# A change to a kernel

A Trainium2 kernel in raw Bass. Each change is traced through the code before it is run; then its result is given, and at the end why.

## The inputs

From the reference program:

~~~python
kernel_name = 'mk_gnn_resnorm_d2_gnn_r8_460da1'
~~~

The reference program's inputs, by name, type and shape:

~~~text
x: float32 [12500, 64]
src: int32 [400000]
dst: int32 [400000]
edge_attr_3: float32 [400000, 3]
L0_gnn_g: float32 [64, 192]
L0_gnn_mu: float32 [3, 3]
L0_gnn_sigma: float32 [3, 3]
L0_gnn_root_w: float32 [64, 64]
L0_gnn_bias: float32 [64]
L1_gnn_W_self1: float32 [64, 64]
L1_gnn_W_neigh1: float32 [64, 64]
L1_gnn_b1: float32 [64]
L1_gnn_W_self2: float32 [64, 64]
L1_gnn_W_neigh2: float32 [64, 64]
L1_gnn_b2: float32 [64]
~~~

## The kernel

This version passes the check below. Parts that the changes do not touch are left out, as marked.

~~~python
from contextlib import ExitStack
import concourse.bass as bass
from concourse import mybir
F32 = mybir.dt.float32
I32 = mybir.dt.int32
F16 = mybir.dt.float16
BF16 = mybir.dt.bfloat16
ALU = mybir.AluOpType
ACT = mybir.ActivationFunctionType
AX_X = mybir.AxisListType.X
P = 128
D = 64
K = 3
# ... lines 14 to 16 left out
NT = 98
KB = 32
W = 4
JW = P // W
NU = JW // 2
RU = 4
U = 4
CB = KB // U
HB = NT // 2
HP = NT + 1
GW = NT * W
CW = HP * W
NW = NT * JW
AW = K * D + 1
TW = 3 * D
PK = 4096
DT = 2
T4 = 16
# ... lines 35 to 40 stand in the diff
TW_ = T_X + 2 * JW + 2
LW = JW // 2
BIG = float(1 << 23)
PIECES = 14
PARTS = ((0, 26), (26, 24), (50, 24), (74, 24))
def gnn_kernel(nc, x, src, dst, attr, g, mu, sigma, root_w, bias, w_self1, w_neigh1, b1,
# ... lines 47 to 49 left out
    NB = NT * KB
    GE = KB * P
# ... lines 52 to 62 left out
    with ExitStack() as ctx:
        def sb(name, shape, dt=F32):
            return ctx.enter_context(nc.sbuf_tensor(name, shape, dt))
        def sem(name):
            return ctx.enter_context(nc.semaphore(name))
        rA = sb("rA", [P, NT * AW])
# ... lines 69 to 88 stand in the diff
        sq_nat = rA[0:NT, A * GE:(A + 1) * GE]
        wst = rA[:, 0:K * NB].rearrange("p (k b) -> p k b", k=K)
        w_nat = rB[0:NT, 0:K * GE].rearrange("p (k e) -> p k e", k=K)
# ... lines 92 to 95 left out
        src_st = rE[:, 0:NB].bitcast(I32)
        src_nat = rE[0:NT, o_src:o_src + GE]
        hi_st = rE[:, o_src:o_src + NB].bitcast(I32)
        dst_nat = rE[0:NT, o_dst:o_dst + GE]
        hit_t = rE[0:NT, o_dst:o_dst + KB * NT].rearrange("p (k t) -> p k t", t=NT)
        hit_j = rE[0:NT, o_dst + KB * NT:o_dst + KB * NT + KB * JW].rearrange("p (k j) -> p k j", j=JW)
        sel = rE[0:NT, o_dst:o_dst + JW * JW].rearrange("p (e j) -> p e j", j=JW)
        sel2 = rE[0:NT, o_dst + JW * JW:o_dst + 2 * JW * JW].rearrange("p (e j) -> p e j", j=JW)
        o = o_dst + KB * (NT + JW)
        tabf, rank = rE[:, o:o + TW_], rE[:, o + TW_:o + TW_ + JW]
        o += TW_ + JW
        hist = rE[:, o:o + 2 * JW].rearrange("p (c j) -> p c j", c=2)
        tb = rE[:, o + 2 * JW:o + 8 * JW].rearrange("p (k j) -> p k j", j=JW)
        o += 8 * JW
# ... lines 110 to 116 stand in the diff
        ring = rA[:, 0:2 * NT * P // 2].bitcast(BF16).rearrange("p (s h n) -> p s h n", s=2, n=P)
        x_all = rE[:, 600:600 + NT * D].rearrange("p (t d) -> p t d", d=D)
        o = 600 + NT * D
        cat0 = rE[:, o:o + 2048].rearrange("p (s t c) -> p s t c", s=2, t=4)
# ... lines 121 to 127 stand in the diff
        catT = gcol[:, 256:256 + 2 * P].rearrange("p (s c) -> p s c", s=2)
        tot = gcol[:, 512:512 + 2 * D].rearrange("p (s d) -> p s d", s=2)
# ... lines 130 to 138 left out
        cols = sb("cols", [P, 2, 4, KB])
# ... lines 140 to 148 left out
        iota = sb("iota", [P, P])
# ... lines 150 to 154 left out
        tile128 = sb("tile128", [P, NT])
# ... lines 156 to 162 left out
        zero = sb("zero", [P, 2 * P], BF16)
        local = sb("local", [P, CB])
# ... lines 165 to 174 left out
        sca = sb("sca", [P, 2, KB])
        scb = sb("scb", [P, 2, KB])
# ... lines 177 to 179 left out
        wi = sb("wi", [P, 2, KB], I32)
        wf = sb("wf", [P, 2, KB])
        cf = sb("cf", [P, 2, U])
        ci = sb("ci", [P, 2, U], I32)
        both, behind2, merged_i, parts_i, parts = sca, bmx, winw, wi, wf
        win_p = bmn
# ... lines 186 to 192 stand in the diff
        s_pre = sem("s_pre")
        s_wt = sem("s_wt")
# ... lines 195 to 215 left out
        s_tick = [sem(f"s_tick{k}") for k in range(5)]
        a_idx = [sem(f"a_idx{s}") for s in range(2)]
# ... lines 218 to 226 stand in the diff
        a_list = sem("a_list")
        a_hand = sem("a_hand")
# ... lines 229 to 231 left out
        a_evac = sem("a_evac")
# ... lines 233 to 237 left out
        x_add = sem("x_add")
        f_dig = sem("f_dig")
        f_st = [sem(f"f_st{k}") for k in range(len(PARTS))]
        f_step = sem("f_step")
# ... lines 242 to 258 left out
        dn = [{k: sem(f"d{n}_{k}") for k in ("sum", "cat", "tr", "ca", "mm", "post", "sd", "out0", "out1", "T")}
# ... lines 260 to 267 left out
        def evacuate(eng, n, done):
# ... lines 269 to 272 left out
            (eng.copy if eng is nc.scalar else eng.tensor_copy)(o, i).then_inc(done, 1)
# ... lines 274 to 282 left out
        NORM = ((11, 0, 28), (18, 28, 56), (25, 56, 84), (27, 84, NT))
# ... lines 284 to 288 left out
        def _(sp):
# ... lines 290 to 353 left out
            for part, (base, n) in enumerate(PARTS):
                end = part == len(PARTS) - 1
# ... lines 356 to 373 left out
            for part, (base, n) in enumerate(PARTS):
                sp.reg_mov(sent[part], 1)
                with sp.Fori(0, tiles[n], 1) as c:
# ... lines 377 to 380 left out
                    sp.sem_inc(s_tick[4], 1)
# ... lines 382 to 390 left out
            for part in range(len(PARTS)):
                sp.wait_ge(f_st[part], sp.snap(sent[part], min_val=1, max_val=1 << 24))
                sp.sem_inc(s_tick[4], 1)
# ... lines 394 to 412 left out
        def _(pool):
            pool.iota(iota[:], [[1, P]], base=0, channel_multiplier=0, allow_small_or_imprecise_dtypes=True).then_inc(s_const, 1)
            pool.wait_ge(s_const, 1)
            pool.iota(pidx[:], [[1, 1]], base=0, channel_multiplier=1, allow_small_or_imprecise_dtypes=True).then_inc(s_const, 1)
            pool.wait_ge(s_const, 2)
            pool.iota(iperm[:], [[1, NT], [NT, W]], base=0, channel_multiplier=0, allow_small_or_imprecise_dtypes=True).then_inc(s_const, 1)
            pool.wait_ge(s_const, 3)
            pool.iota(tile128[:], [[P, NT]], base=0, channel_multiplier=0, allow_small_or_imprecise_dtypes=True).then_inc(s_const, 1)
            pool.wait_ge(s_const, 4)
            pool.iota(tile_g[:], [[-GW * JW, NT]], base=0, channel_multiplier=0, allow_small_or_imprecise_dtypes=True).then_inc(s_const, 1)
            pool.wait_ge(s_const, 5)
# ... lines 424 to 435 stand in the diff
                                out=gath[:, s, u * CB + b, :], out_offset=None, in_=x,
                                in_offset=bass.IndirectOffsetOnAxis(ap=idx[:, s, u * CB + b:u * CB + b + 1], axis=0),
                            ).then_inc(a_g[s][u], 16)
        @block.scalar
        def _(act):
# ... lines 441 to 454 left out
            for j in range(K * A):
# ... lines 456 to 459 left out
            act.wait_ge(s_sq, 2 * K * A)
            for k in range(K):
                act.activation(w_nat[:, k, :], w_nat[:, k, :], ACT.Exp).then_inc(s_nat[2 + k], 1)
            for n in range(2 * QUADS, FIELDS * QUADS):
# ... lines 464 to 477 stand in the diff
                for u in range(U):
                    ahead = u < U - 1 or not last
# ... lines 480 to 492 stand in the diff
                        act.copy(stage[:, s, :, j * 2 * W:(j + 1) * 2 * W].rearrange("p h (w n) -> p w h n", w=2),
                                 pu[j % 3][:, :, 0:CW].rearrange("p w (h n) -> p w h n", n=W)).then_inc(a_evac, 1)
                        if ahead:
                            rows(s2, u2, jj)
# ... lines 497 to 502 stand in the diff
                for s in range(2):
# ... lines 504 to 506 left out
            def deviation_of(b, lo, hi):
                act.wait_ge(e_st, b + 1)
                act.activation(stat[:, 2, lo:hi], stat[:, 1, lo:hi], ACT.Sqrt, bias=eps_t[:], scale=1.0 / D).then_inc(e_sd, 1)
            def rows_of(c):
                s, n = c % 2, min(4, NT - 4 * c)
                act.copy(cat0[:, s, 0:n, K * D:2 * P], x_all[:, 4 * c:4 * c + n, :]).then_inc(e_xc, 1)
# ... lines 513 to 516 left out
            for c in range(25):
# ... lines 518 to 521 left out
                for h in range(2):
                    ins = act.copy(catT0[:, s, h, 0:n, :], pb[2 * s + h][:, 0:n * P].rearrange("p (t q) -> p t q", q=P))
                ins.then_inc(e_ca, 1)
# ... lines 525 to 536 left out
            for n in range(2):
# ... lines 538 to 541 left out
                def transposed(t, s):
                    act.wait_ge(m["tr"], t + 3)
                    act.wait_ge(m["mm"], t + 1)
                    act.copy(catT[:, s, :], pb[2 + s][:, 0:P]).then_inc(m["ca"], 1)
# ... lines 546 to 565 left out
        def _(pe):
# ... lines 567 to 590 left out
            for c in range(2):
                pe.wait_ge(s_hit, c + 1)
                for k in range(KB):
                    t = pe.matmul(pb[6 + c][0:NT, 0:JW], hit_t[:, k, :], hit_j[:, k, :], start=(k == 0), stop=(k == KB - 1))
                t.then_inc(s_hist, 1)
            pe.wait_ge(s_pre_t, 1)
            pe.matmul(pb[5][0:NT, 0:2], tri[0:NT, :], top[0:NT, :], start=True, stop=True).then_inc(s_tile, 1)
            pe.wait_ge(s_same, 1)
            pe.matmul(pb[4][0:NT, 256:257], ones_t, same_p[:, 0:1], start=True, stop=True).then_inc(s_same, 1)
# ... lines 600 to 602 left out
            pe.wait_ge(s_evv, done_dve(FIELDS * QUADS - 1))
            pe.wait_ge(s_tabw, 1)
# ... lines 605 to 618 stand in the diff
            def part_of(word, c, size, top):
                v = pe.snap(word, min_val=0, max_val=(1 << 24) - 1)
                return pe.snap(v // size if c else v % size, min_val=1, max_val=top)
            def pairs(bank, many, slot, before):
                ins = pe.matmul(bank[:, 0:1], zero[:, 0:P], zero[:, 0:1], start=True, stop=False, skip_group_check=True)
                if before is not None:
                    ins.then_inc(before, 1)
                with pe.Fori(0, many, 1):
                    q = pe.snap(xr, min_val=1, max_val=1 << 24)
                    r = slot(q)
                    pe.wait_ge(x_rdy, q)
                    for b in range(2):
                        ins = pe.matmul(bank[:, 0:CW], lo1h[:, bass.ds(r, 1), :, b].rearrange("p o c -> p (o c)"),
                                        comp[:, bass.ds(r, 1), b, :].rearrange("p o c -> p (o c)"), start=False, stop=False,
                                        skip_group_check=True)
                    ins.then_inc(x_used, 1)
# ... lines 635 to 641 stand in the diff
                    pe.wait_ge(a_col, 32 * t + 33)
# ... lines 643 to 662 stand in the diff
                elif n >= 3:
                    pe.wait_ge(a_evac, t * NU + n)
            def unit(t, n, pairs_w):
                evacuated(t, n)
                pe.wait_ge(a_pair, t * NU + (n + 1))
                for w in range(2):
                    if pairs_w == 0:
                        r = 2 * n % (2 * RU)
                        ins = pe.matmul(pu[n % 3][:, w, 0:CW], lo_flat[:, r, w, :], comp[:, r, w, :], start=True, stop=True)
                        if n % (NU // U) == 2 and w == 0:
                            ins.then_inc(a_chunk, 1)
                    for p in range(pairs_w):
                        r = ((2 * n + w) * pairs_w + p) % (2 * RU)
                        for b in range(2):
                            ins = pe.matmul(pu[n % 3][:, w, 0:CW], lo1h[:, r, :, b], comp[:, r, b, :],
                                            start=(p == b == 0), stop=(p == pairs_w - 1 and b == 1))
                            if n % (NU // U) == 2 and w == p == b == 0:
                                ins.then_inc(a_chunk, 1)
                ins.then_inc(a_used, 1)
            def next_of(t):
                return pe.snap((t + 1) % 2, min_val=0, max_val=1)
            def first_tile(t):
                s = pe.snap(t % 2, min_val=0, max_val=1)
                pe.wait_ge(a_col, 32 * t + 33)
                pe.sem_inc(s_tick[0], 1)
                for u in range(U):
                    if u % 2 == 0:
                        pe.load(many_w, tab[0:1, bass.ds(s * TW_ + (T_X + u // 2 * LW), LW)])
                    for n in range(u * NU // U, (u + 1) * NU // U):
                        evacuated(t, n)
                        pe.sem_inc(s_tick[0], 1)
# ... lines 694 to 698 left out
                        if n % (NU // U) == 1:
# ... lines 700 to 706 left out
                pe.sem_inc(a_list, 1)
            def tile_counts(t, pairs_w, late=True):
# ... lines 709 to 714 stand in the diff
                        if n % (NU // U) == 1:
                            chunk(t, s, u)
                pe.reg_mov(xw, words[T_X - T_TILES])
                pe.reg_mov(xn, words[T_XT - T_TILES])
            with pe.Fori(0, DT, 1) as i:
                first_tile(i)
            tile_counts(DT, 2, late=False)
            with pe.Fori(0, T4 - DT - 1, 1) as i:
                tile_counts(i + (DT + 1), 2)
            with pe.Fori(0, TM - T4, 1) as i:
                tile_counts(i + T4, 1)
# ... lines 726 to 731 stand in the diff
            pe.wait_ge(s_cfg, 5)
            planes = pe.value_load(cfg[0:1, 2:3], min_val=1, max_val=3)
            wins = pe.value_load(cfg[0:1, 3:4], min_val=1, max_val=JW)
            tiles = {n: pe.value_load(cfg[0:1, f:f + 1], min_val=1, max_val=n) for n, f in FIX.items()}
            fixed = pe.alloc_register("fixed")
            pe.reg_mov(fixed, 16)
            for part, (base, n) in enumerate(PARTS):
                with pe.Fori(0, tiles[n], 1):
                    pe.wait_ge(f_tab, pe.snap(fixed, min_val=16, max_val=16 * NT + 16))
                    pe.sem_inc(s_tick[0], 1)
# ... lines 742 to 751 left out
            def turned(c):
# ... lines 753 to 757 left out
                for h in range(2):
                    for t in range(n):
                        ins = pe.transpose(pb[2 * s + h][:, t * P:(t + 1) * P], cat0[:, s, t, h * P:(h + 1) * P], ident[:])
                ins.then_inc(e_tr, 1)
            def weighted(c):
# ... lines 763 to 766 left out
                for t in range(n):
                    for h in range(2):
                        ins = pe.matmul(pb[6 + s][:, t * D:(t + 1) * D], catT0[:, s, h, t, :], w0[:, h, :],
                                        start=(h == 0), stop=(h == 1))
                ins.then_inc(e_mm, 1)
# ... lines 772 to 780 left out
            for n in range(2):
# ... lines 782 to 788 left out
                def dense(t, s):
                    pe.wait_ge(m["sum"], t + 1)
                    pe.matmul(pb[s][:, 0:1], zero[:, 0:P], zero[:, 0:1], start=True, stop=False, skip_group_check=True)
                    with pe.Fori(0, planes, 1):
                        v = pe.snap(ready[s], min_val=16, max_val=1 << 24)
                        for h in range(2):
                            pe.wait_ge(d_ld[s][h], v)
                            for k in range(HB):
                                hi = h * HB + k
                                ins = pe.matmul(pb[s][:, 0:TW], ring[:, s, hi, :], table[:, hi].rearrange("p c d -> p (c d)"),
# ... lines 799 to 821 left out
        def _(dve):
# ... lines 823 to 899 left out
            for c in range(2):
                ins = V.tensor_scalar(inner[0:NT, c, :], inner[0:NT, c, :], top[0:NT, c:c + 1], None, ALU.max)
# ... lines 902 to 932 left out
            for c in range(2):
                V.tensor_copy(sca[0:NT, c, :], pb[6 + c][0:NT, 0:JW])
                ins = V.tensor_copy(hist[0:NT, c, :], pb[6 + c][0:NT, 0:JW])
# ... lines 936 to 950 left out
            for c in range(2):
                ins = V.tensor_scalar(upto[:, c, :], upto[:, c, :], pb[5][0:NT, c:c + 1], None, ALU.add)
            link(ins)
            first, pairs, flag, at, code, rest = [tb[0:NT, k, :] for k in range(6)]
# ... lines 955 to 1008 left out
            V.tensor_copy(iota_h[:], iota[:])
            V.tensor_scalar(win_p[:], iota[:, 0:JW], float(GW * P), None, ALU.mult)
            V.memset(comp[:].rearrange("p r b c -> p (r b) c")[:, :, GW:CW], 1.0)
            V.memset(gr[:], -1.0e6)
            V.memset(lr[:], -1.0)
            V.memset(wgath[:, :, :, K * D:AW], 1.0).then_inc(a_ones, 1)
            V.memset(bound[:], 0.0)
            dve.wait_ge(s_outw, 16 * K)
            dve.wait_ge(s_eva, done_act(FIELDS * QUADS - 1))
# ... lines 1018 to 1040 stand in the diff
                                locol[:, bass.ds(b, 2)][:, None, :].broadcast_to([P, P, 2]), ALU.is_equal)
                for h in range(2):
                    out_c = comp[:, r, h, 0:GW] if one else comp[:, bass.ds(r, 1), h, 0:GW].rearrange("p o c -> p (o c)")
                    if isinstance(base, float):
                        ins = V.tensor_scalar(out_c, iperm[:], base, gcol[:, bass.ds(b + h, 1)], ALU.add, ALU.is_equal)
                    else:
                        ins = V.tensor_scalar(out_c, iperm[:], gcol[:, bass.ds(b + h, 1)], base, ALU.subtract, ALU.is_equal)
                return ins
            def ones_at(r, j, at, even):
                V.tensor_tensor(lo1h[:, r], iota_2[:], lr[:, None, bass.ds(even, 2)].broadcast_to([P, P, 2]), ALU.is_equal)
                for h in range(2):
                    ins = V.tensor_scalar(comp[:, r, h, 0:GW], iperm[:], float(GW * j), gr[:, bass.ds(at + h, 1)],
# ... lines 1053 to 1064 left out
            def rest_used():
                dve.wait_ge(x_used, dve.snap(xr, min_val=1, max_val=1 << 24) + (2 * RU - 1))
            words = [dve.alloc_register(f"word{k}") for k in range(T_X + 2)]
# ... lines 1068 to 1072 left out
            def words_of(t, s):
                dve.wait_ge(a_col, t * 32 + 33)
# ... lines 1075 to 1100 stand in the diff
            def at_hand(t, pairs_w):
                dve.wait_ge(a_pair, t * NU)
# ... lines 1103 to 1109 left out
            def merge(t):
                dve.wait_ge(a_col, t * 32 + 33)
                dve.sem_inc(s_tick[3], 1)
# ... lines 1113 to 1118 left out
                V.tensor_scalar(gr[:, 0:AT1], gcol[:, bass.ds(b0, AT1)], tile_base(t), float(P), ALU.add, ALU.mult).then_inc(a_mrg, 1)
# ... lines 1120 to 1122 left out
                for j in range(JW):
# ... lines 1124 to 1126 left out
                    ins = V.tensor_copy(both[:, :, j], gr[:, bass.ds(at, 2)])
                ins.then_inc(a_mrg, 1)
                step(3)
                V.tensor_tensor(both[:], both[:], win_p[:, None, :].broadcast_to([P, 2, JW]), ALU.subtract).then_inc(a_mrg, 1)
                step(4)
                V.tensor_scalar(behind2[:], both[:, 0, :], 0.0, BIG, ALU.is_lt, ALU.mult).then_inc(a_mrg, 1)
# ... lines 1133 to 1140 left out
            def merged_counts(t, last=False):
                s = slot_of(t)
                dve.wait_ge(a_pair, t * NU)
# ... lines 1144 to 1146 left out
                for u in range(U):
                    for n in range(u * NU // U, (u + 1) * NU // U):
                        dve.wait_ge(a_used, t * NU + (n + 1))
                        r = 2 * n % (2 * RU)
                        for w in range(2):
                            j = 2 * n + w
                            V.tensor_scalar(lo_flat[:, r, w, :], iota_h[:], parts[:, 1, j:j + 1], None, ALU.is_equal)
                            ins = V.tensor_scalar(comp[:, r, w, 0:GW], iperm[:], parts[:, 0, j:j + 1], None, ALU.is_equal)
                        ins.then_inc(a_pair, 1)
# ... lines 1156 to 1165 left out
            def base_of(t):
                V.tensor_scalar(wbase[:], win_g[:], tile_base(t), None, ALU.add).then_inc(a_base, 1)
                dve.wait_ge(a_base, t + 1)
                dve.sem_inc(s_tick[3], 1)
# ... lines 1170 to 1172 left out
            def first_tile(t):
# ... lines 1174 to 1186 left out
                dve.wait_ge(a_evac, t * NU + (NU + 2))
                dve.sem_inc(s_tick[3], 1)
                bound_of(t, s)
            def listed(t, s):
                with dve.Fori(0, dve.snap(xn, min_val=1, max_val=JW), 1) as e:
                    v = dve.snap(xw[0], min_val=JW, max_val=(1 << 24) - 1)
                    j = dve.snap(v % JW, min_val=0, max_val=JW - 1)
                    b0, many = dve.snap(xw[1], min_val=0, max_val=NB), dve.snap(v // JW, min_val=1, max_val=NB // 2)
                    dve.wait_ge(a_used, t * NU + (NU + RU))
                    dve.sem_inc(s_tick[3], 1)
                    rest_of(b0, many, wbase[:, bass.ds(j, 1)])
                    dve.load(xw, tab[0:1, bass.ds(s * TW_ + e * 2 + (T_X + 2), 2)])
# ... lines 1199 to 1205 stand in the diff
            def tile_counts(t, pairs_w, late=True):
                s = slot_of(t)
                words_of(t, s)
                at_hand(t, pairs_w)
                if not late:
                    base_of(t)
                for u in range(U):
                    for n in range(u * NU // U, (u + 1) * NU // U):
                        dve.wait_ge(a_used, t * NU + (n + 1 + RU - RU // pairs_w))
                        for w in range(2):
# ... lines 1216 to 1221 left out
                            for p in range(pairs_w):
                                ins = ones_at((j * pairs_w + p) % (2 * RU), j, at + 2 * p, even + 2 * p)
                        ins.then_inc(a_pair, 1)
# ... lines 1225 to 1234 left out
            dve.wait_ge(x_used, dve.snap(xr, min_val=1, max_val=1 << 24) + (2 * RU - 1))
            dve.sem_inc(a_pair, DT * NU)
# ... lines 1237 to 1239 left out
            dve.wait_ge(a_used, T4 * NU + RU)
            for _ in range(22):
                dve.sem_inc(s_tick[3], 1)
            with dve.Fori(0, TM - T4, 1) as i:
                tile_counts(i + T4, 1)
            dve.wait_ge(a_pair, TM * NU)
            merge(TM)
            for _ in range(1):
                dve.sem_inc(s_tick[3], 1)
            with dve.Fori(0, NT - 1 - TM, 1) as i:
# ... lines 1250 to 1256 stand in the diff
            V.tensor_copy(bound[:, 0:1], stat[:, 0, 0:1]).then_inc(s_bound, 1)
            dve.wait_ge(s_bound, 2)
            link(V.tensor_reduce(stat[0:1, 0, 0:1], pb[5][0:1, 0:P], AX_X, ALU.max))
            link(V.tensor_scalar(stat[0:1, 0, 0:1], stat[0:1, 0, 0:1], 256.0, None, ALU.is_ge))
            for f, n in [(f, n) for n, f in FIX.items()] + [(2, 3), (3, JW), (4, PIECES)]:
                V.tensor_scalar(cfg[0:1, f:f + 1], stat[0:1, 0, 0:1], float(n - 1), 1.0, ALU.mult, ALU.add).then_inc(s_cfg, 1)
# ... lines 1263 to 1274 left out
            for part, (base, n) in enumerate(PARTS):
                dve.sem_inc(f_st[part], 1)
                dve.reg_mov(sent, 1)
                with dve.Fori(0, tiles[n], 1) as c:
# ... lines 1279 to 1281 left out
                    dve.sem_inc(s_tick[3], 1)
                    dve.wait_ge(f_tab, dve.snap(fixed, min_val=16, max_val=16 * NT + 16))
                    dve.sem_inc(s_tick[3], 1)
                    with dve.Fori(0, wins, 1) as cw:
# ... lines 1286 to 1290 left out
                        V.tensor_tensor(fbase[:], tile_g[:, bass.ds(v, 1)], win_g[:, bass.ds(w, 1)], ALU.add).then_inc(f_step, 1)
                        dve.wait_ge(f_step, q)
# ... lines 1293 to 1301 stand in the diff
                        V.tensor_copy(digits[0], left).then_inc(f_step, 1)
                        dve.wait_ge(f_step, q + 3)
                        V.tensor_tensor(digits[1], left, digits[0], ALU.subtract).then_inc(x_add, 1)
                        dve.reg_add(xk, xk, 1)
                        dve.reg_add(step, step, 4)
                        dve.wait_ge(x_add, dve.snap(xk, min_val=1, max_val=1 << 24))
                        dve.sem_inc(s_tick[3], 1)
                    dve.sem_inc(f_dig, 1)
                    dve.reg_add(fixed, fixed, 16)
# ... lines 1311 to 1313 left out
                dve.sem_inc(s_tick[3], 1)
# ... lines 1315 to 1320 left out
            def scale(c, s, n):
                if c >= 2:
                    dve.wait_ge(e_tr, c - 1)
                V.tensor_tensor(cat0[:, s, 0:n, 0:K * D], acc[:, 4 * c:4 * c + n, 0:K * D],
                                rcnt[:, 4 * c:4 * c + n, None].broadcast_to([P, n, K * D]), ALU.mult).then_inc(e_cat, 1)
            def biased(c, s, n):
                dve.wait_ge(e_mm, c + 1)
                V.tensor_tensor(z0[:, s, 0:n, :], pb[6 + s][:, 0:n * D].rearrange("p (t d) -> p t d", d=D),
                                bias_t[:, 0:1, :].broadcast_to([P, n, D]), ALU.add).then_inc(e_z, 1)
            def residual(c, s, n):
                dve.wait_ge(e_y, c + 1)
                V.tensor_tensor(acc[:, 4 * c:4 * c + n, 0:D], y0[:, s, 0:n, :], x_all[:, 4 * c:4 * c + n, :], ALU.add).then_inc(e_res, 1)
            def normed_part(b, part):
                _, lo, hi = NORM[b]
# ... lines 1335 to 1338 left out
                if part == 0:
                    dve.wait_ge(e_res, (hi + 3) // 4)
                    dve.wait_ge(e_cat, (hi + 3) // 4)
# ... lines 1342 to 1345 left out
                elif part == 2:
                    link(V.tensor_tensor(h1, h0, h0, ALU.mult))
                    V.tensor_reduce(stat[:, 1, lo:hi], h1, AX_X, ALU.add).then_inc(e_st, 1)
# ... lines 1349 to 1378 left out
            for n in range(2):
                m = dn[n]
                table = (T1, T2)[n]
                dve.sem_inc(m["sum"], 2)
# ... lines 1383 to 1387 left out
                    V.tensor_reduce(tot[:, s, :], pb[s][:, 0:TW].rearrange("p (c d) -> p d c", c=3), AX_X, ALU.add).then_inc(m["sum"], 1)
# ... lines 1389 to 1398 left out
                def hidden(t, s, i):
                    dve.wait_ge(m["mm"], t + 3)
                    V.tensor_tensor(zt, pb[4 + s][:, 0:D], bias_t[:, 1, :], ALU.add).then_inc(d_st, 1)
# ... lines 1402 to 1405 left out
                    V.scalar_tensor_tensor(rt, zt, 0.0, piece_of(T2, t, 0), ALU.max, ALU.subtract).then_inc(d_st, 1)
# ... lines 1407 to 1409 left out
                    V.tensor_tensor(piece_of(T2, t, 2), rt, piece_of(T2, t, 1), ALU.subtract).then_inc(m["post"], 1)
                def normed(t, s, i):
# ... lines 1412 to 1421 left out
                    dve.sem_inc(s_tick[3], 1)
# ... lines 1423 to 1427 left out
                    V.tensor_scalar(ot[:, s, :], ht, bag[:, 0:1], rs, ALU.subtract, ALU.mult).then_inc(m["post"], 1)
# ... lines 1429 to 1441 left out
        "L1_gnn_W_self1", "L1_gnn_W_neigh1", "L1_gnn_b1", "L1_gnn_W_self2", "L1_gnn_W_neigh2", "L1_gnn_b2"]
def kernel(**inputs):
# ... lines 1444 to 1450 stand in the diff
        arrays[f"in_{name}"] = a
        args.append(nc.dram_tensor(f"in_{name}", a.shape, mybir.dt.from_np(a.dtype), kind="ExternalInput").ap())
# ... lines 1453 to 1457 left out
~~~

## The check

Each version is built for the chip and then run in the instruction-level simulator with its race detector on. The run must end, and the outputs must be finite and agree with the reference within bounds. A version can fail by a data race, a semaphore race, a deadlock, NaN or inf, wrong values, a read of memory that it has not written, or a refusal by the build. The simulator fills memory that was never written with NaN and refuses most reads of bytes that still belong to an earlier tile.

## Change 1, to the kernel above

~~~diff
--- before.py
+++ after.py
@@ -35,6 +35,9 @@
 TM = 48
 AT1, AT2 = 40, 104
 LP = AT2 + 8
+RE = 13896
+ROWS = (1, 2, 1, 0)
+RB = sum(ROWS)
 T_WIN, T_B0, T_CHUNK, T_TILES, T_XT = 0, 11, 12, 12 + U, 12 + U + U // 2
 PO = 256
 T_X = T_XT + 1
@@ -69,20 +72,20 @@
         rB = sb("rB", [P, 2 * HP * P // 2])
         gcol = sb("gcol", [P, NB + 2])
         locol = sb("locol", [P, NB + 2], BF16)
-        rE = sb("rE", [P, 12872])
+        rE = sb("rE", [P, RE])
         acc = rA[:].rearrange("p (t a) -> p t a", a=AW)
         stage = rB[:].bitcast(BF16).rearrange("p (s h n) -> p s h n", s=2, n=P)
         gath = rE[:, 0:2 * KB * D].rearrange("p (s b d) -> p s b d", s=2, d=D)
         o = 2 * KB * D
         wgath = rE[:, o:o + 2 * CB * AW].rearrange("p (s b a) -> p s b a", s=2, a=AW)
         o += 2 * CB * AW
-        onehot = rE[:, o:o + CB * P].rearrange("p (b n) -> p b n", n=P)
-        o += CB * P
+        onehot = rE[:, o:o + 2 * CB * P].rearrange("p (s b n) -> p s b n", s=2, n=P)
+        o += 2 * CB * P
         comp = rE[:, o:o + RU * 4 * CW // 2].bitcast(F16).rearrange("p (r b c) -> p r b c", r=2 * RU, b=2)
         o_lo = o + RU * 4 * CW // 2
         lo1h = rE[:, o_lo:o_lo + RU * 4 * P // 2].bitcast(F16).rearrange("p (r c b) -> p r c b", r=2 * RU, b=2)
         lo_flat = rE[:, o_lo:o_lo + RU * 4 * P // 2].bitcast(F16).rearrange("p (r w c) -> p r w c", r=2 * RU, w=2)
-        assert o_lo + RU * 4 * P // 2 <= 12872
+        assert o_lo + RU * 4 * P // 2 <= RE
         o_src = 2 * KB * D
         o_dst = o
         attr_nat = rA[0:NT, 0:A * GE].rearrange("p (e a) -> p e a", a=A)
@@ -110,7 +113,7 @@
         wj = rE[:, o:o + 2 * KB].bitcast(I32).rearrange("p (c k) -> p c k", c=2)
         wg = rE[:, o + 2 * KB:o + 4 * KB].rearrange("p (c k) -> p c k", c=2)
         near, rel, place = [rE[:, o + k * JW:o + (k + 1) * JW] for k in range(3)]
-        assert o + 4 * KB <= 12872
+        assert o + 4 * KB <= RE
         dst_col = gcol[:, 0:NB]
         T1 = rB[:, 0:NT * TW // 2].bitcast(BF16).rearrange("p (t c d) -> p t c d", c=3, d=D)
         T2 = rE[:, 0:NT * TW // 2].bitcast(BF16).rearrange("p (t c d) -> p t c d", c=3, d=D)
@@ -121,7 +124,7 @@
         catT0 = rE[:, o + 2048:o + 4096].rearrange("p (s h t c) -> p s h t c", s=2, h=2, t=4)
         z0 = rE[:, o + 4096:o + 4608].rearrange("p (s t d) -> p s t d", s=2, d=D)
         y0 = rE[:, o + 4608:o + 5120].rearrange("p (s t d) -> p s t d", s=2, d=D)
-        assert o + 5120 <= 12872
+        assert o + 5120 <= RE
         f0 = rE[:, 0:GW // 2].bitcast(BF16)
         r1 = rE[:, 200:200 + GW]
         cat = gcol[:, 0:2 * P].rearrange("p (s c) -> p s c", s=2)
@@ -186,7 +189,8 @@
         pw = [ctx.enter_context(nc.psum_tensor(f"pw{i}", [P, 2, 512], F32)) for i in range(4)]
         pb = [pw[i // 2][:, i % 2, :] for i in range(8)]
         pu = [pw[0], pw[1], pw[3]]
-        sums = pb[4]
+        sums = pb[4:6]
+        extra = pb[6]
         s_load = {k: sem(f"s_load_{k}") for k in ("src", "dst", "attr")}
         s_pad = sem("s_pad")
         s_const = sem("s_const")
@@ -218,9 +222,11 @@
         a_col = sem("a_col")
         a_g = [[sem(f"a_g{s}{u}") for u in range(U)] for s in range(2)]
         a_wg = sem("a_wg")
+        a_wgd = sem("a_wgd")
+        a_land = sem("a_land")
         a_loc = sem("a_loc")
-        a_oh = sem("a_oh")
-        a_comb = sem("a_comb")
+        a_oh = [sem(f"a_oh{s}") for s in range(2)]
+        a_comb = [sem(f"a_comb{s}") for s in range(2)]
         a_add = sem("a_add")
         a_base = sem("a_base")
         a_chunk = sem("a_chunk")
@@ -424,12 +430,15 @@
             pool.iota(win_g[:], [[-GW, JW]], base=0, channel_multiplier=0, allow_small_or_imprecise_dtypes=True).then_inc(s_const, 1)
             pool.wait_ge(s_v, H_DONE)
             pool.wait_ge(s_src, 16)
-            pool.sem_inc(a_wg, 4 * 2 * U)
+            pool.sem_inc(a_wg, 2 * U)
+            pool.sem_inc(a_wgd, 2 * U)
             with pool.Fori(0, NT // 2, 1) as i:
                 for s in range(2):
                     pool.wait_ge(a_idx[s], 16 * (i + 1))
                     for u in range(U):
-                        pool.wait_ge(a_wg, 8 * U * i + (4 * U * s + 4 * u + 4))
+                        pool.wait_ge(a_wg, 2 * U * i + (U * s + u + 1))
+                        pool.sem_inc(s_tick[1], 1)
+                        pool.wait_ge(a_wgd, 2 * U * i + (U * s + u + 1))
                         pool.sem_inc(s_tick[1], 1)
                         for b in range(CB):
                             pool.indirect_dma_start(
@@ -464,14 +473,15 @@
                 if on_act(n):
                     evacuate(act, n, s_eva)
             act.sem_inc(a_evac, 2)
-            act.sem_inc(a_chunk, 1)
+            act.sem_inc(a_chunk, 2)
             def rows(s, u, v):
-                for b in range(2 * v, 2 * v + 2):
+                for b in range(sum(ROWS[:v]), sum(ROWS[:v + 1])):
                     bb = u * CB + b
                     for k in range(K):
                         ins = act.activation(wgath[:, u % 2, b, k * D:(k + 1) * D], gath[:, s, bb, :], ACT.Copy,
                                              scale=cols[:, s, 1 + k, bb:bb + 1])
-                ins.then_inc(a_wg, 1)
+                    if b == RB - 1:
+                        ins.then_inc(a_wg, 1)
             def windows(i, s, last):
                 act.wait_ge(a_st[s], 16 * i + 1)
                 act.sem_inc(s_tick[2], 1)
@@ -480,13 +490,13 @@
                     s2, u2 = (s, u + 1) if u < U - 1 else (1 - s, 0)
                     i2 = i if (u < U - 1 or s == 0) else i + 1
                     if ahead:
-                        act.wait_ge(a_chunk, 2 * U * i + (U * s + u + 1))
+                        act.wait_ge(a_chunk, 2 * U * i + (U * s + u + 2))
                         act.sem_inc(s_tick[2], 1)
                         if u2 == 0:
                             act.wait_ge(a_col, 64 * i2 + (32 * s2 + 33))
                             act.sem_inc(s_tick[2], 1)
                         act.wait_ge(a_g[s2][u2], 16 * CB * (i2 + 1))
-                        act.sem_inc(s_tick[2], 1)
+                        act.sem_inc(a_land, 1)
                     for jj in range(4):
                         j = 4 * u + jj
                         act.wait_ge(a_used, 2 * NU * i + (s * NU + j + RU + 1))
@@ -497,6 +507,7 @@
             act.wait_ge(a_ones, 1)
             act.wait_ge(a_col, 33)
             act.wait_ge(a_g[0][0], 16 * CB)
+            act.sem_inc(a_land, 1)
             for v in range(4):
                 rows(0, 0, v)
             with act.Fori(0, NT // 2 - 1, 1) as i:
@@ -605,14 +616,16 @@
             pe.sem_inc(a_used, RU)
             pe.sem_inc(x_used, 2 * RU)
             pe.sem_inc(x_add, 1)
-            pe.matmul(sums[:, 0:AW], zero[:, 0:P], zero[:, 0:AW], start=True, stop=True).then_inc(a_comb, 2)
-            oh = pe.alloc_register("oh")
+            for k in range(2):
+                pe.matmul(sums[k][:, 0:AW], zero[:, 0:P], zero[:, 0:AW], start=True, stop=True).then_inc(a_comb[k], 1)
+            oh = [pe.alloc_register(f"oh{k}") for k in range(2)]
             xr = pe.alloc_register("xr")
             xk = pe.alloc_register("xk")
             many_w = [pe.alloc_register(f"many{k}") for k in range(LW)]
             xw = pe.alloc_register("xw")
             xn = pe.alloc_register("xn")
-            pe.reg_mov(oh, 1)
+            for k in range(2):
+                pe.reg_mov(oh[k], 1)
             pe.reg_mov(xr, 1)
             pe.reg_mov(xk, 1)
             words = [pe.alloc_register(f"word{k}") for k in range(T_X + 1 - T_TILES)]
@@ -635,7 +648,7 @@
                     pe.reg_add(xr, xr, 1)
             def rest(many):
                 pe.wait_ge(x_add, pe.snap(xk, min_val=1, max_val=1 << 24))
-                pairs(pb[5], many, lambda q: q % RU + RU, None)
+                pairs(extra, many, lambda q: q % RU + RU, None)
                 pe.reg_add(xk, xk, 1)
             def chunk(t, s, u):
                 if u == 0:
@@ -643,20 +656,19 @@
                     pe.sem_inc(s_tick[0], 1)
                     pe.load(words, tab[0:1, bass.ds(s * TW_ + T_TILES, T_X + 1 - T_TILES)])
                 many = part_of(words[u // 2], u % 2, P, NT)
-                pe.wait_ge(a_wg, 4 * U * t + (8 * U + 4 * u + 4))
+                pe.wait_ge(a_wg, U * t + (2 * U + u + 1))
                 pe.sem_inc(s_tick[0], 1)
+                pe.wait_ge(a_wgd, U * t + (2 * U + u + 1))
+                pe.sem_inc(s_tick[0], 1)
+                side = u % 2
                 with pe.Fori(0, many, 1):
-                    k = pe.snap(oh, min_val=1, max_val=1 << 24)
-                    pe.wait_ge(a_add, k + 1)
-                    pe.sem_inc(s_tick[0], 1)
-                    for h in range(2):
-                        pe.wait_ge(a_oh, 2 * k + h)
-                        for b in range(CB // 2):
-                            bb = h * (CB // 2) + b
-                            ins = pe.matmul(sums[:, 0:AW], onehot[:, bb, :], wgath[:, u % 2, bb, :],
-                                            start=(bb == 0), stop=(bb == CB - 1))
-                        ins.then_inc(a_comb, 1)
-                    pe.reg_add(oh, oh, 1)
+                    k = pe.snap(oh[side], min_val=1, max_val=1 << 24)
+                    pe.wait_ge(a_oh[side], k + 1)
+                    for bb in range(CB):
+                        ins = pe.matmul(sums[side][:, 0:AW], onehot[:, side, bb, :], wgath[:, side, bb, :],
+                                        start=(bb == 0), stop=(bb == CB - 1))
+                    ins.then_inc(a_comb[side], 1)
+                    pe.reg_add(oh[side], oh[side], 1)
             def evacuated(t, n):
                 if n == 0:
                     pe.wait_ge(a_evac, t * NU + 2)
@@ -709,6 +721,9 @@
                 s = pe.snap(t % 2, min_val=0, max_val=1) if not isinstance(t, int) else t % 2
                 for u in range(U):
                     for n in range(u * NU // U, (u + 1) * NU // U):
+                        if late and n == 2:
+                            pe.wait_ge(x_add, pe.snap(xk, min_val=1, max_val=1 << 24))
+                            pe.sem_inc(s_tick[0], 1)
                         unit(t, n, pairs_w)
                         if late and n == 2 // max(1, pairs_w) - 1:
                             listed(next_of(t) if not isinstance(t, int) else 1 - t % 2)
@@ -726,6 +741,7 @@
             with pe.Fori(0, NT - 1 - TM, 1) as i:
                 tile_counts(i + TM, 0)
             tile_counts(NT - 1, 0)
+            pe.wait_ge(a_evac, NT * NU + 2)
             listed((NT - 1) % 2)
             pe.wait_ge(s_bound, 1)
             pe.matmul(pb[5][0:1, 0:P], bound[:, 0:1], ident[:], start=True, stop=True).then_inc(s_bound, 1)
@@ -1018,23 +1034,28 @@
             dve.wait_ge(s_evv, done_dve(FIELDS * QUADS - 1))
             link(V.memset(rA[:], 0.0))
             dve.sem_inc(a_add, 1)
-            dve.sem_inc(a_oh, 1)
+            for k in range(2):
+                dve.sem_inc(a_oh[k], 1)
             ck = dve.alloc_register("ck")
-            prev = dve.alloc_register("prev")
+            cs = [dve.alloc_register(f"cs{k}") for k in range(2)]
+            prev = [dve.alloc_register(f"prev{k}") for k in range(2)]
             xr = dve.alloc_register("xr")
             xk = dve.alloc_register("xk")
             many_w = [dve.alloc_register(f"many{k}") for k in range(LW)]
             xw = [dve.alloc_register(f"xw{k}") for k in range(2)]
             xn = dve.alloc_register("xn")
             dve.reg_mov(ck, 1)
-            dve.reg_mov(prev, 0)
+            for k in range(2):
+                dve.reg_mov(prev[k], 0)
+                dve.reg_mov(cs[k], 1)
             dve.reg_mov(xr, 1)
             dve.reg_mov(xk, 1)
-            def add_sums(k):
-                dve.wait_ge(a_comb, 2 * k)
+            def add_sums(k, side):
+                done = dve.snap(cs[side], min_val=1, max_val=1 << 24)
+                a = acc[:, bass.ds(dve.snap(prev[side], min_val=0, max_val=NT - 1), 1), :].rearrange("p t a -> p (t a)")
+                dve.wait_ge(a_comb[side], done)
                 dve.wait_ge(a_add, k)
-                a = acc[:, bass.ds(dve.snap(prev, min_val=0, max_val=NT - 1), 1), :].rearrange("p t a -> p (t a)")
-                V.tensor_tensor(a, sums[:, 0:AW], a, ALU.add).then_inc(a_add, 1)
+                V.tensor_tensor(a, sums[side][:, 0:AW], a, ALU.add).then_inc(a_add, 1)
             def ones_of(r, b, base):
                 one = isinstance(r, int)
                 V.tensor_tensor(lo1h[:, r] if one else lo1h[:, bass.ds(r, 1)].rearrange("p o c b -> p (o c) b"), iota_2[:],
@@ -1075,26 +1096,34 @@
                 dve.sem_inc(s_tick[3], 1)
                 dve.load(words, tab[0:1, bass.ds(s * TW_, T_X + 2)])
             def prepare(t, s, u):
+                dve.wait_ge(a_land, U * t + (u + 1))
+                dve.sem_inc(s_tick[3], 1)
+                dve.wait_ge(a_chunk, U * t + (u + 1))
+                dve.sem_inc(s_tick[3], 1)
+                n, side = CB - RB, u % 2
+                here = cols[:, bass.ds(s, 1), :, u * CB:(u + 1) * CB].rearrange("p o f b -> p (o f) b")
+                V.tensor_tensor(wgath[:, side, RB:CB, 0:K * D].rearrange("p b (k d) -> p b k d", d=D),
+                                gath[:, bass.ds(s, 1), u * CB + RB:(u + 1) * CB, :].rearrange("p o b d -> p (o b) d")[:, :, None, :]
+                                .broadcast_to([P, n, K, D]),
+                                here[:, 1:1 + K, RB:CB].rearrange("p k b -> p b k")[:, :, :, None].broadcast_to([P, n, K, D]),
+                                ALU.mult).then_inc(a_wgd, 1)
                 first = part_of(words[T_CHUNK + u], 0, P, 0, NT - 1)
                 many = part_of(words[T_CHUNK + u], 1, P, 1, NT)
                 with dve.Fori(0, many, 1) as c:
                     k = dve.snap(ck, min_val=1, max_val=1 << 24)
                     tile = nc.s_assert_within(first + c, 0, NT - 1,
                                               skip_runtime_bounds_check_because="first + many <= NT")
-                    for h in range(2):
-                        lo, hi = h * (CB // 2), (h + 1) * (CB // 2)
-                        dve.wait_ge(a_comb, 2 * k + (h - 1))
-                        if h == 0:
-                            dve.wait_ge(a_oh, 2 * k - 1)
-                            V.tensor_scalar(local[:], cols[:, bass.ds(s, 1), 0, u * CB:(u + 1) * CB].rearrange("p o b -> p (o b)"),
-                                            tile128[:, bass.ds(tile, 1)], None, ALU.subtract).then_inc(a_loc, 1)
-                            dve.wait_ge(a_loc, k)
-                        else:
-                            add_sums(k)
-                            dve.reg_mov(prev, tile)
-                        V.tensor_tensor(onehot[:, lo:hi, :], iota[:, None, :].broadcast_to([P, CB // 2, P]),
-                                        local[:, lo:hi, None].broadcast_to([P, CB // 2, P]),
-                                        ALU.is_equal).then_inc(a_oh, 1)
+                    made = [dve.snap(cs[k], min_val=1, max_val=1 << 24) for k in range(2)]
+                    for k2 in range(2):
+                        dve.wait_ge(a_oh[k2], made[k2])
+                    V.tensor_scalar(local[:], here[:, 0, :], tile128[:, bass.ds(tile, 1)], None, ALU.subtract).then_inc(a_loc, 1)
+                    add_sums(k, side)
+                    dve.wait_ge(a_loc, k)
+                    V.tensor_tensor(onehot[:, side], iota[:, None, :].broadcast_to([P, CB, P]),
+                                    local[:, :, None].broadcast_to([P, CB, P]),
+                                    ALU.is_equal).then_inc(a_oh[side], 1)
+                    dve.reg_mov(prev[side], tile)
+                    dve.reg_add(cs[side], cs[side], 1)
                     dve.reg_add(ck, ck, 1)
             def tile_base(t):
                 return tile_g[:, t:t + 1] if isinstance(t, int) else tile_g[:, bass.ds(t, 1)]
@@ -1199,7 +1228,7 @@
                     rest_used()
                     dve.wait_ge(a_evac, t * NU + (NU + 2))
                     counts = stage[:, bass.ds(s, 1), :, bass.ds(j * W, W)].rearrange("p o h n -> p (o h) n")
-                    V.tensor_tensor(counts, pb[5][:, 0:CW].rearrange("p (h n) -> p h n", n=W), counts, ALU.add).then_inc(x_add, 1)
+                    V.tensor_tensor(counts, extra[:, 0:CW].rearrange("p (h n) -> p h n", n=W), counts, ALU.add).then_inc(x_add, 1)
                     dve.reg_add(xk, xk, 1)
                 dve.wait_ge(x_add, dve.snap(xk, min_val=1, max_val=1 << 24))
                 bound_of(t, s)
@@ -1250,7 +1279,9 @@
                 merged_counts(i + TM)
             merged_counts(NT - 1, True)
             listed(NT - 1, (NT - 1) % 2)
-            add_sums(dve.snap(ck, min_val=1, max_val=1 << 24))
+            end = dve.snap(ck, min_val=1, max_val=1 << 24)
+            add_sums(end, 0)
+            add_sums(end + 1, 1)
             V.memset(x_all[:, NT - 1, :], 0.0).then_inc(e_clr, 1)
             dve.wait_ge(a_bnd, NT)
             link(V.tensor_reduce(stat[:, 0, 0:1], bound[:, 0:NT], AX_X, ALU.max))
@@ -1293,9 +1324,9 @@
                         dve.sem_inc(s_tick[3], 1)
                         rest_of(dve.snap(word % PK, min_val=0, max_val=NB - 2), dve.snap(word // PK, min_val=1, max_val=NB // 2), fbase[:])
                         rest_used()
-                        V.tensor_copy(f0, pb[5][:, 0:GW]).then_inc(f_step, 1)
+                        V.tensor_copy(f0, extra[:, 0:GW]).then_inc(f_step, 1)
                         dve.wait_ge(f_step, q + 1)
-                        V.tensor_tensor(r1, pb[5][:, 0:GW], f0, ALU.subtract).then_inc(f_step, 1)
+                        V.tensor_tensor(r1, extra[:, 0:GW], f0, ALU.subtract).then_inc(f_step, 1)
                         dve.wait_ge(f_step, q + 2)
                         digits = [stage[:, k, 0:NT, bass.ds(w * W, W)] for k in range(2)]
                         left = r1.rearrange("p (h n) -> p h n", n=W)
@@ -1444,7 +1475,7 @@
     import numpy as np
     import concourse.bacc as bacc
     from concourse.bass_utils import run_bass_kernel_spmd
-    nc = bacc.Bacc("TRN2", target_bir_lowering=False, num_devices=1)
+    nc = bacc.Bacc("TRN2", target_bir_lowering=False, num_devices=1, dynamic_dma_scratch_size=8192)
     arrays, args = {}, []
     for name in _INS:
         a = np.ascontiguousarray(inputs[name])
~~~

### Trace

1. Diff hunks in order.
   - Constants RE=13896, ROWS, RB=4.
   - rE grows from 12872 to 13896 floats; `onehot` gains a side axis; the asserts use RE.
   - `sums` becomes pb[4] and pb[5]; `extra` becomes pb[6].
   - New semaphores `a_wgd`, `a_land`; `a_oh` and `a_comb` are split in two.
   - Pool presets 2U and waits on both scale counters.
   - ACT scales rows 0..3 and increments `a_land`; the `a_chunk` preset becomes 2.
   - PE: two zero matmuls, `chunk` per side, `rest` into `extra`, a new wait at n==2, and a wait before the final `listed`.
   - DVE: two `cs`/`prev`, new `add_sums`, new `prepare` with a multiply, and `extra` in its readers.
   - DMA scratch is set to 8192.

2. Space in rE. gath ends at 4096, wgath at 4096+3088=7184, onehot at 7184+2048=9232. CW=396, so comp takes 3168 and ends at 12400; lo1h takes 1024 and ends at 13424, below 13896.
   The set-up area starts at o_dst=9232: +3136+1024=13392, +85+32=13509, +256=13765, +128=13893. The assert holds by three floats. src_nat ends at 8192, so the new onehot bytes 8208..9232 meet no older view there. The x_all/cat0 area ends at 600+6272+5120=11992.

3. Total SBUF. rE gains 4096 bytes per partition. The scratch carveout is 16 KiB per the Trainium skill's size table; the new 8192 gives back 8192 if that is the previous size, a net gain of space. Whether Pool's gathers overrun a smaller ring is not decided by printed lines.

4. Row split. `rows` gives v=0: b 0; v=1: b 1,2; v=2: b 3; v=3: none. `if b == RB - 1` increments `a_wg` once per chunk, and the unbound `ins` at v=3 is never touched.
   PE waits U*t+2U+u+1: 9 for (0,0), which is preset 8 plus one. Pool waits 1 at (0,0,0), covered by the preset. At i=1, s=0, u=0 it waits 9, meaning chunk 0 of tile 0 has been scaled by ACT, and likewise by DVE through `a_wgd`. The gath slot is not overwritten early.

5. Does DVE read gath before it lands? ACT increments `a_land` once before the loop and once per `ahead`, each after `wait_ge(a_g[...])`. Chunk c has landed at value c+1, and DVE waits U*t+u+1=c+1. Weights in `cols` are covered by the `a_col` wait before `a_land`. The SP line that reloads `cols` is left out.

6. wgath reuse. `a_chunk` is raised at units with n%4==2, after chunk c's matmuls at n%4==1. After chunk c it is 2+c+1. ACT, preparing c+1, waits c+2, that is chunk c-1 done. DVE, preparing c, waits c+1, that is chunk c-2 done. First trips: c=0 waits 1, c=1 waits 2, both met by the preset; c=2 waits 3, chunk 0. Both protect the side about to be overwritten.

7. DVE multiply operands. Output is [P,4,3,64] with b step 193. gath has steps 64,0,1 and cols has 1,32,0. These are three free dimensions, all SBUF fp32, starting at partition 0, so no quadrant mismatch. The column K*D stays at 1.0 from the memset.

8. Run `prepare`. First trip, side 0: cs=1, prev=0, ck=1. `a_oh` is 1 on both sides, so the waits pass. local is written. `add_sums(1,0)` waits a_comb[0]≥1 (zero matmul) and a_add≥1, adds zeros to acc[0], a_add=2. The onehot raises a_oh[0] to 2; PE waits k+1=2. Second trip on the side: cs=2, a_comb[0]≥2 is the first chunk's matmul; prev is that tile. Interleaved sides share ck, so acc updates stay serial through a_add.

9. PE dropped `wait_ge(a_add, k + 1)`. Can it overwrite sums before DVE reads it? `add_sums` is now issued before the onehot instruction whose increment PE awaits. The Trainium skill says the VectorE queue is strict FIFO and that the next op starts once the pipe empties (a next op that is not held starts earlier), though it warns this is no visibility fence for a same-engine read-after-write. The hazard here is a PSUM read finishing before a later DVE instruction completes, so a_oh covers it. Overwriting onehot[side] follows the a_comb wait.

10. `extra` shares pw[3] with units 2,5,8,11,14. Unit 0 waits a_evac t*NU+2, so unit 14 of the previous tile is out. `listed` runs after n=0 (pairs_w=2) or n=1. Before unit 2, PE waits x_add≥xk, raised by DVE's read of `extra`. Trip: xk=1, rest, xk=2; the read makes x_add 2, and the wait passes only then. With late=False no `listed` is issued. After the last tile, `wait_ge(a_evac, NT * NU + 2)` demands 1570, exactly preset 2 plus 98*16.

11. Could that wait stall for ever? DVE's `listed` needs previous-tile a_used and a_evac, which ACT supplies without unit 2 of the new tile. Ring slots are also free: `rest` uses 4..7 while the early units use 0..3. DVE's exact position of `listed` and `prepare` is left out. The new waits of `prepare` need unit 4(c-2)+2 and evacuations below 4(c-1), well behind PE's chunk c after unit 4c+1. No cycle appears.

12. End. `add_sums(end,0)` then `(end+1,1)` wait each side's last a_comb, and a_add advances by one between them. Both banks are read before the DVE copy that raises s_bound, so the PE write of pb[5] follows. x_all's last row overlaps wgath side 1, whose matmuls are finished by then. The fallback readers use `extra`; its PE caller is left out, though `rest` itself targets `extra`. The later pb[6] matmuls follow e_cat/e_tr chains.

13. Weighing: the riskiest access is `extra` in a bank that units also use, closed by the x_add wait at n==2 together with unit 0's a_evac wait. The next is sums without the a_add wait, closed by DVE order. What remains is hidden users of a_chunk or cols, and register or semaphore room. No printed line leads to a failure, so a pass is expected.

Verdict before the run: it passes the check (chance of passing: 80 in 100).

### Result

The version passed the check. It also gave the right result on a Trainium2 chip.

## Why change 1 passed

A near version failed with a data race:

~~~text
PsumBankConflict: PSUM bank conflict (core 0): DVE READ(pw2) and the earlier PE WRITE(pw2) both use PSUM bank 4, partitions 0-31, and nothing orders them: the earlier instruction is PE instruction #3262 and engine DVE is only synchronized with PE instructions through #3254.
Prior Instruction I-5556 :  PE Matmult out=[dt.float32@pw2_set:[[1024, 128], [1, 193]]] in=[dt.float32@rE_set+5447:[[13896, 128], [1, 193]], dt.float32@rE_set+8080:[[13896, 128], [1, 128]]] start_tensor_calc=False stop_tensor_calc=True tile_size=(128, 128) tile_position=(0, 0)  update:S[a_comb0]++1
[cut]
~~~

From that version to this one (the hunks that bear on the fault; 3 others are left out):

~~~diff
--- before.py
+++ after.py
@@ -191,5 +190,6 @@
         pb = [pw[i // 2][:, i % 2, :] for i in range(8)]
         pu = [pw[0], pw[1], pw[3]]
-        sums = pb[4]
+        sums = pb[4:6]
+        extra = pb[6]
         s_load = {k: sem(f"s_load_{k}") for k in ("src", "dst", "attr")}
         s_pad = sem("s_pad")
@@ -618,5 +618,5 @@
             pe.sem_inc(x_add, 1)
             for k in range(2):
-                pe.matmul(sums[:, k * SB:k * SB + AW], zero[:, 0:P], zero[:, 0:AW], start=True, stop=True).then_inc(a_comb[k], 1)
+                pe.matmul(sums[k][:, 0:AW], zero[:, 0:P], zero[:, 0:AW], start=True, stop=True).then_inc(a_comb[k], 1)
             oh = [pe.alloc_register(f"oh{k}") for k in range(2)]
             xr = pe.alloc_register("xr")
@@ -649,5 +649,5 @@
             def rest(many):
                 pe.wait_ge(x_add, pe.snap(xk, min_val=1, max_val=1 << 24))
-                pairs(pb[5], many, lambda q: q % RU + RU, None)
+                pairs(extra, many, lambda q: q % RU + RU, None)
                 pe.reg_add(xk, xk, 1)
             def chunk(t, s, u):
@@ -666,5 +666,5 @@
                     pe.wait_ge(a_oh[side], k + 1)
                     for bb in range(CB):
-                        ins = pe.matmul(sums[:, side * SB:side * SB + AW], onehot[:, side, bb, :], wgath[:, side, bb, :],
+                        ins = pe.matmul(sums[side][:, 0:AW], onehot[:, side, bb, :], wgath[:, side, bb, :],
                                         start=(bb == 0), stop=(bb == CB - 1))
                     ins.then_inc(a_comb[side], 1)
@@ -722,4 +722,7 @@
                 for u in range(U):
                     for n in range(u * NU // U, (u + 1) * NU // U):
+                        if late and n == 2:
+                            pe.wait_ge(x_add, pe.snap(xk, min_val=1, max_val=1 << 24))
+                            pe.sem_inc(s_tick[0], 1)
                         unit(t, n, pairs_w)
                         if late and n == 2 // max(1, pairs_w) - 1:
@@ -739,4 +742,5 @@
                 tile_counts(i + TM, 0)
             tile_counts(NT - 1, 0)
+            pe.wait_ge(a_evac, NT * NU + 2)
             listed((NT - 1) % 2)
             pe.wait_ge(s_bound, 1)
@@ -1048,8 +1052,9 @@
             dve.reg_mov(xk, 1)
             def add_sums(k, side):
-                dve.wait_ge(a_comb[side], dve.snap(cs[side], min_val=1, max_val=1 << 24))
+                done = dve.snap(cs[side], min_val=1, max_val=1 << 24)
+                a = acc[:, bass.ds(dve.snap(prev[side], min_val=0, max_val=NT - 1), 1), :].rearrange("p t a -> p (t a)")
+                dve.wait_ge(a_comb[side], done)
                 dve.wait_ge(a_add, k)
-                a = acc[:, bass.ds(dve.snap(prev[side], min_val=0, max_val=NT - 1), 1), :].rearrange("p t a -> p (t a)")
-                V.tensor_tensor(a, sums[:, side * SB:side * SB + AW], a, ALU.add).then_inc(a_add, 1)
+                V.tensor_tensor(a, sums[side][:, 0:AW], a, ALU.add).then_inc(a_add, 1)
             def ones_of(r, b, base):
                 one = isinstance(r, int)
@@ -1223,5 +1229,5 @@
                     dve.wait_ge(a_evac, t * NU + (NU + 2))
                     counts = stage[:, bass.ds(s, 1), :, bass.ds(j * W, W)].rearrange("p o h n -> p (o h) n")
-                    V.tensor_tensor(counts, pb[5][:, 0:CW].rearrange("p (h n) -> p h n", n=W), counts, ALU.add).then_inc(x_add, 1)
+                    V.tensor_tensor(counts, extra[:, 0:CW].rearrange("p (h n) -> p h n", n=W), counts, ALU.add).then_inc(x_add, 1)
                     dve.reg_add(xk, xk, 1)
                 dve.wait_ge(x_add, dve.snap(xk, min_val=1, max_val=1 << 24))
~~~

The place that could most easily have broken is `sums`. PE fills one side while DVE adds the other, and `chunk` no longer waits on `a_add`. What keeps this right is `sums = pb[4:6]`: side 0 lies in bank 4 and side 1 in bank 5.

The near version kept both sides in `pb[4]`, at columns `side * SB`. Its message names a PE write to bank 4 that updates `a_comb0` (side 0, last of its eight matmuls) and a DVE read of the same bank. The reader is likely `add_sums` on side 1. A side 0 read precedes the one-hot whose `a_oh[0]` gates that write, while in `add_sums` the side 1 read waits on PE through `a_comb[1]`, which does not cover that write. DVE had synchronized through #3254, eight instructions short of #3262.

The deciding rule is in the message and the Trainium skill's PSUM page: two engines conflict by bank and quadrant, even at disjoint columns. Before the change, `pe.wait_ge(a_add, k + 1)` kept PE off the bank until DVE had read it.

Bank 5 was freed by moving `extra` to `pb[6]`, which units 2, 5, 8, 11 and 14 also use. The `x_add` wait at `n == 2`, unit 0's `a_evac` wait and the final `pe.wait_ge(a_evac, NT * NU + 2)` order those uses. Removing one of them: not run.

The trace in hindsight. Steps 9 and 10 decided it: same-side reuse, and `extra` beside the units. The reasons were incomplete. No step tests a side 0 write against a side 1 read, the near version's conflict; step 13 credits `sums` to "closed by DVE order", but across the sides the separate banks close it.

Step 11 is false in "a_used and a_evac, which ACT supplies": PE raises `a_used` by `ins.then_inc(a_used, 1)`, ACT only `a_evac`. Its finding of no cycle stands. Step 2's "bytes 8208..9232" are float offsets, and outside the set-up area the later views `cat0`, `catT0` and `T2` also cover them.

Recounted and right: 13893 under 13896, the ninth scale count, and 98*16+2 = 1570.

Steps 3, 5, 11 and 12 partly rested on left-out lines. The pass settles ring size, `cols` reload and `listed` placement for this run; the chip's result was also right.

To carry over. When an accumulator is split in two so that PE can fill one half while DVE reads the other, check that the halves lie in different PSUM banks (or quadrants), then check every user of the bank that another buffer was moved into.
